# A change to a kernel

A Trainium2 kernel in Tile for eight cores. Each change is traced through the code before it is run; then its result is given, and at the end why.

## The inputs

From the reference program:

~~~python
kernel_name = 'mk_xattn_ffn_d1_seqx_r8_830582'
~~~

The reference program's inputs, by name, type and shape, before any split over the cores:

~~~text
x: bfloat16 [128, 64, 128]
ctx_1024: bfloat16 [128, 64, 128]
L0_xattn_Wq: bfloat16 [128, 128]
L0_xattn_bq: bfloat16 [128]
L0_xattn_Wk: bfloat16 [128, 128]
L0_xattn_bk: bfloat16 [128]
L0_xattn_Wv: bfloat16 [128, 128]
L0_xattn_bv: bfloat16 [128]
L0_xattn_Wo: bfloat16 [128, 128]
L0_xattn_bo: bfloat16 [128]
L0_ffn_weight: bfloat16 [128, 128]
L0_ffn_bias: bfloat16 [128]
L0_ffn_so_conv_w: bfloat16 [32, 4]
L0_ffn_so_conv_b: bfloat16 [32]
L0_ffn_so_gamma: bfloat16 [32]
L0_ffn_so_beta: bfloat16 [32]
L0_ffn_so_lin_w: bfloat16 [128, 32]
L0_ffn_so_lin_b: bfloat16 [128]
L0_ffn_si_conv_w: bfloat16 [32, 4]
L0_ffn_si_conv_b: bfloat16 [32]
L0_ffn_si_gamma: bfloat16 [32]
L0_ffn_si_beta: bfloat16 [32]
L0_ffn_si_lin_w: bfloat16 [128, 32]
L0_ffn_si_lin_b: bfloat16 [128]
~~~

## The kernel

This version passes the check below.

~~~python
import ml_dtypes
import numpy as np
from concourse import mybir
F32 = mybir.dt.float32
BF16 = mybir.dt.bfloat16
ACTF = mybir.ActivationFunctionType
ALU = mybir.AluOpType
AX = mybir.AxisListType
EPS = 1e-5
NEG = -3.0e38
SAFE = 1.0e30
LNEXP = "natural_log_exp_and_others"
def input_shard_spec():
    return {
        "x": (("core_a", "core_b", "hbm"), None, None),
        "ctx_1024": (("core_a", "core_b", "hbm"), None, None),
    }
def _const_bf16():
    ident = np.eye(128, dtype=np.float32)
    ones_row = np.zeros((128, 128), np.float32)
    ones_row[0] = 1.0
    return np.concatenate([ident, ones_row], axis=1).astype(ml_dtypes.bfloat16)
def _const_f32():
    d = np.arange(128)
    mq = ((d[:, None] // 8) % 4 == np.arange(4)[None, :]).astype(np.float32)
    mb = (d[:, None] // 64 == np.arange(2)[None, :]).astype(np.float32)
    mbr = ((d[:, None] // 32) % 2 == np.arange(2)[None, :]).astype(np.float32)
    m4 = (d[:, None] // 4 == np.arange(32)[None, :]).astype(np.float32)
    return np.concatenate([mq, mb, mbr, m4], axis=1)
def _const_late():
    d = np.arange(128)
    fold = (d[:, None] % 64 == d[None, :] % 64).astype(np.float32) / 16.0
    ident = np.eye(128, dtype=np.float32)
    one = np.ones((128, 128), np.float32)
    epsr = np.tile(np.array([[0.0, EPS / 8.0]], np.float32), (128, 8))
    return np.concatenate([fold, ident, one, epsr], axis=1)
def kernel(tc, ins, outs):
    nc = tc.nc
    x, ctx, out = ins["x"], ins["ctx_1024"], outs[0]
    groups = [list(range(8))]
    d_cb = nc.inline_tensor(_const_bf16(), name="d_cb")
    d_cf = nc.inline_tensor(_const_f32(), name="d_cf")
    d_cl = nc.inline_tensor(_const_late(), name="d_cl")
    PE = nc.tensor
    isq = 1.0 / float(np.sqrt(np.float32(8.0)))
    def row(n):
        return ins[n].rearrange("(o d) -> o d", o=1)
    with (
        tc.sbuf_pool(name="w", bufs=1) as wp,
        tc.sbuf_pool(name="big", bufs=1) as bp,
        tc.sbuf_pool(name="work", bufs=3) as kp,
        tc.psum_pool(name="ps", bufs=2) as pp,
    ):
        x_sb = bp.tile([128, 4, 2, 128], BF16, name="x_sb")
        c_sb = bp.tile([128, 8, 128], BF16, name="c_sb")
        cb = wp.tile([128, 256], BF16, name="cb")
        cf = wp.tile([128, 40], F32, name="cf")
        cl = wp.tile([128, 400], F32, name="cl")
        wq = [wp.tile([128, 128], BF16, name="w_" + n) for n in "qkvo"]
        wff = wp.tile([128, 128], BF16, name="wff")
        lin = wp.tile([128, 2, 2, 32], BF16, name="lin")
        rowsA = wp.tile([3, 128], BF16, name="rowsA")
        rowsB = wp.tile([4, 128], BF16, name="rowsB")
        biasb = wp.tile([128, 128], BF16, name="biasb")
        lrow = wp.tile([1, 512], BF16, name="lrow")
        every = wp.tile([128, 8, 2], F32, name="every")
        gath = bp.tile([128, 2, 8, 256], BF16, name="gath")
        gath3 = bp.tile([64, 4, 8, 256], BF16, name="gath3")
        xv = x.rearrange("(G b) (p tt) d -> G (b p) tt d", G=4, tt=2).rearrange("G p tt d -> p G tt d")
        cv = ctx.rearrange("(T b) k d -> T (b k) d", b=2).rearrange("T p d -> p T d")
        nc.scalar.dma_start(out=cb[:], in_=d_cb[:, :])
        nc.sync.dma_start(out=x_sb[:, 0:2, :, :], in_=xv[:, 0:2, :, :])
        xn = x.rearrange("(G b) s d -> G (b s) d", G=4).rearrange("G (tt p) d -> p G tt d", tt=2)
        nc.sync.dma_start(out=x_sb[:, 2, :, :], in_=xn[:, 2, :, :])
        nc.sync.dma_start(out=x_sb[:, 3, :, :], in_=xn[:, 3, :, :])
        nc.scalar.dma_start(out=c_sb[:, 0:4, :], in_=cv[:, 0:4, :])
        nc.sync.dma_start(out=wq[1][:], in_=ins["L0_xattn_Wk"][:, :])
        nc.sync.dma_start(out=wq[0][:], in_=ins["L0_xattn_Wq"][:, :])
        nc.sync.dma_start(out=cf[:], in_=d_cf[:, :])
        nc.sync.dma_start(out=wq[2][:], in_=ins["L0_xattn_Wv"][:, :])
        g = nc.gpsimd
        for i, n in enumerate(["bq", "bk", "bv"]):
            g.dma_start(out=rowsA[i : i + 1, :], in_=row("L0_xattn_" + n))
        nc.sync.dma_start(out=c_sb[:, 4:8, :], in_=cv[:, 4:8, :])
        nc.sync.dma_start(out=wq[3][:], in_=ins["L0_xattn_Wo"][:, :])
        for i, n in enumerate(["so", "si"]):
            g.dma_start(out=rowsB[0:1, i * 32 : i * 32 + 32], in_=row(f"L0_ffn_{n}_gamma"))
            g.dma_start(out=rowsB[1:2, i * 32 : i * 32 + 32], in_=row(f"L0_ffn_{n}_beta"))
            g.dma_start(out=rowsB[2 + i : 3 + i, :], in_=ins[f"L0_ffn_{n}_conv_w"].rearrange("(o g) f -> o (g f)", o=1))
        nc.sync.dma_start(out=lrow[:, 384:512], in_=row("L0_xattn_bo"))
        nc.sync.dma_start(out=cl[:], in_=d_cl[:, :])
        nc.sync.dma_start(out=wff[:], in_=ins["L0_ffn_weight"][:, :])
        for i, n in enumerate(["so", "si"]):
            nc.sync.dma_start(out=lin[:, 0, i, :], in_=ins[f"L0_ffn_{n}_lin_w"][:, :])
            nc.sync.dma_start(out=lrow[:, i * 128 : i * 128 + 128], in_=row(f"L0_ffn_{n}_lin_b"))
        nc.sync.dma_start(out=biasb[:], in_=row("L0_ffn_bias").broadcast_to([128, 128]))
        ident, ones1 = cb[:, 0:128], cb[0:1, 128:256]
        c_mq, c_mb, c_mbr, c_m4 = cf[:, 0:4], cf[:, 4:6], cf[:, 6:8], cf[:, 8:40]
        c_fold, c_idf, c_one1, c_eps = cl[:, 0:128], cl[:, 128:256], cl[0:1, 256:384], cl[0:1, 384:400]
        ET = mybir.EngineType
        with (
            tc.collective(replica_groups=groups, shared_outs=[every[:], gath[:], gath3[:]], sems=7) as cc,
            tc.manual_schedule(engines={ET.PE, ET.DVE, ET.Activation, ET.Pool}),
        ):
            V, A, P = nc.vector, nc.scalar, nc.gpsimd
            A.preload_act_table_set(LNEXP)
            warm = wp.tile([128, 128], BF16, name="warm")
            V.memset(warm[:], 0.0)
            xc_ps = pp.tile([128, 512], F32, name="xc_ps", tag="xc", bufs=1)
            def spin(n, t=None):
                for _ in range(n):
                    PE.matmul(xc_ps[:, 384:512] if t is None else t[:], warm[:], warm[:], start=True, stop=True)
            def late_spin():
                t = pp.tile([128, 128], F32, name="sp_ps", tag="sc", bufs=4)
                return lambda n: spin(n, t)
            spin(34)
            epsc = wp.tile([128, 1], F32, name="epsc")
            V.memset(epsc[:], EPS)
            onec = wp.tile([128, 1], BF16, name="onec")
            V.memset(onec[:], 1.0)
            half = wp.tile([128, 4], F32, name="half")
            V.memset(half[:], -0.5)
            st1 = bp.tile([128, 8, 6], F32, name="st1")
            mv1 = bp.tile([128, 8, 2], F32, name="mv1")
            rs1 = bp.tile([128, 8], F32, name="rs1")
            ve1 = bp.tile([128, 4], F32, name="ve1")
            xn1 = bp.tile([128, 8, 128], BF16, name="xn1")
            x8 = x_sb[:].rearrange("p a b d -> p (a b) d")
            wT = wp.tile([128, 4, 128], BF16, name="wT")
            ctxT = bp.tile([128, 8, 128], BF16, name="ctxT")
            kT = bp.tile([128, 1024], BF16, name="kT")
            vall = bp.tile([128, 8, 16, 2, 9], BF16, name="vall")
            xnT = bp.tile([128, 8, 128], BF16, name="xnT")
            qT = bp.tile([128, 1024], BF16, name="qT")
            qbd = bp.tile([128, 4, 1024], BF16, name="qbd")
            colsA = wp.tile([128, 3], F32, name="colsA")
            for b2 in range(2):
                P.tensor_copy(
                    vall[:, :, :, b2, 8].rearrange("p a b -> p (a b)"), c_mb[:, b2 : b2 + 1].broadcast_to([128, 128]))
            def rsqrt(o, var):
                A.activation(o, var, ACTF.Ln, bias=epsc[:])
                A.activation(o, o, ACTF.Exp, scale=-0.5)
            def stats1(r):
                for i in r:
                    V.bn_stats(st1[:, i, :], x8[:, i, :])
            def aggr1(r):
                for i in r:
                    V.bn_aggr(mv1[:, i, :], st1[:, i, :])
            def apply1(r):
                for i in r:
                    V.tensor_scalar(xn1[:, i, :], x8[:, i, :], mv1[:, i, 0:1], rs1[:, i : i + 1], ALU.subtract, ALU.mult)
            def wtr(i):
                t = pp.tile([128, 128], BF16, name="wT_ps", **({"tag": "av", "bufs": 1} if i == 3 else {"tag": "mm"}))
                PE.transpose(t[:], wq[i][:], ident)
                return lambda f=A.copy: f(wT[:, i, :], t[:])
            def ctx_tr(hf):
                t = pp.tile([128, 4, 128], BF16, name="t_ps", tag="mm")
                for i in range(4):
                    PE.transpose(t[:, i, :], c_sb[:, hf * 4 + i, :], ident)
                d = ctxT[:, hf * 4 : hf * 4 + 4, :]
                return (lambda: A.copy(d, t[:])) if hf == 0 else (lambda: V.tensor_copy(d, t[:]))
            def x_tr(hf):
                t = pp.tile([128, 4, 128], BF16, name="xt_ps", **({"tag": "av", "bufs": 1} if hf else {"tag": "mm"}))
                for i in range(4):
                    PE.transpose(t[:, i, :], xn1[:, hf * 4 + i, :], ident)
                return lambda: V.tensor_copy(xnT[:, hf * 4 : hf * 4 + 4, :], t[:])
            def k_proj(hf):
                t = pp.tile([128, 512], F32, name="k_ps", **({"tag": "sc", "bufs": 4} if hf == 0 else {"tag": "mm"}))
                PE.matmul(t[:], wT[:, 1, :], ctxT[:, hf * 4 : hf * 4 + 4, :], start=True, stop=True)
                return lambda: A.activation(kT[:, hf * 512 : hf * 512 + 512], t[:], ACTF.Identity, bias=colsA[:, 1:2])
            def v_proj(hf):
                t = pp.tile([128, 4, 128], F32, name="v_ps", tag="mm")
                for i in range(4):
                    PE.matmul(t[:, i, :], ctxT[:, hf * 4 + i, :], wT[:, 2, :], start=True, stop=True)
                src = t[:].rearrange("p t (h e) -> p t h e", e=8)
                d = vall[:, hf * 4 : hf * 4 + 4, :, :, :]
                return (
                    lambda: A.activation(d[:, :, :, 0, 0:8], src, ACTF.Copy, scale=c_mb[:, 0:1]),
                    lambda: V.tensor_scalar(d[:, :, :, 1, 0:8], src, c_mb[:, 1:2], None, ALU.mult),
                )
            def q_proj(G, n):
                t = pp.tile([128, 256 * n], F32, name="q_ps", **({"tag": "sc", "bufs": 4} if G < 2 else {"tag": "mm"}))
                for i in range(n):
                    src = xnT[:, (G + i) * 2 : (G + i) * 2 + 2, :]
                    PE.matmul(
                        t[:, i * 256 : i * 256 + 256], wT[:, 0, :],
                        src if G + i >= 2 else src.rearrange("d t p -> d p t"), start=True, stop=True)
                cs = slice(G * 256, (G + n) * 256)
                def ev():
                    if G in (0, 2):
                        V.tensor_scalar(qT[:, cs], t[:], colsA[:, 0:1], None, ALU.add)
                    else:
                        A.activation(qT[:, cs], t[:], ACTF.Identity, bias=colsA[:, 0:1])
                def mask(eng, js, g):
                    gs = slice(g * 256, g * 256 + 256)
                    for j in js:
                        if eng is A:
                            A.mul(qbd[:, j, gs], qT[:, gs], c_mq[:, j : j + 1])
                        else:
                            eng.tensor_scalar(qbd[:, j, gs], qT[:, gs], c_mq[:, j : j + 1], None, ALU.mult)
                return ev, mask
            oT = bp.tile([128, 4, 256], BF16, name="oT")
            rl4 = bp.tile([128, 4, 32], F32, name="rl4")
            mv2 = bp.tile([128, 4, 2, 2], F32, name="mv2")
            rs2 = bp.tile([128, 4, 2], F32, name="rs2")
            chk = bp.tile([128, 4, 32], BF16, name="chk")
            flag = wp.tile([1, 1], mybir.dt.int32, name="flag")
            xb = bp.tile([128, 4, 2, 128], F32, name="xb")
            x1 = bp.tile([128, 4, 2, 128], F32, name="x1")
            fx = bp.tile([128, 4, 2, 2, 128], BF16, name="fx")
            xn2T = bp.tile([128, 4, 2, 128], BF16, name="xn2T")
            bst = bp.tile([128, 2, 6], F32, name="bst")
            cmat = wp.tile([128, 2, 32], BF16, name="cmat")
            S = {}
            XC = [xc_ps, None]
            def scores(G, pair):
                for gq in pair:
                    S["sc", G, gq] = pp.tile([128, 512], F32, name="sc", tag="sc", bufs=4)
                for T2 in range(2):
                    for gq in pair:
                        for b2 in range(2):
                            c0 = G * 256 + T2 * 128 + b2 * 64
                            pr = slice(gq * 32, gq * 32 + 32)
                            PE.matmul(
                                S["sc", G, gq][b2 * 64 : b2 * 64 + 64, T2 * 256 : T2 * 256 + 256],
                                kT[pr, c0 : c0 + 64], qbd[pr, :, c0 : c0 + 64],
                                start=True, stop=True, tile_position=(gq * 32, b2 * 64))
            def ex(G, gq):
                pt = kp.tile([128, 2, 4, 64], BF16, name="pt", tag="pt", bufs=9)
                A.activation(pt[:].rearrange("p b c d -> p (b c d)"), S["sc", G, gq][:], ACTF.Exp, scale=isq)
                S["pt", G, gq] = pt
            def avmm(G, pair):
                if pair == QA:
                    S["av", G] = pp.tile(
                        [128, 2, 2, 8, 9], F32, name="av", **({"tag": "sc", "bufs": 4} if G == 3 else {"tag": "av", "bufs": 1}))
                for T2 in range(2):
                    for j in range(4):
                        for gq in pair:
                            h2, hp = gq // 2, (gq % 2) * 4 + j
                            PE.matmul(
                                S["av", G][h2 * 64 : h2 * 64 + 64, T2, :, hp, :], S["pt", G, gq][:, T2, j, :],
                                vall[:, G * 2 + T2, gq * 4 + j, :, :], start=True, stop=True,
                                tile_position=(0, h2 * 64))
            QA, QB = (0, 2), (1, 3)
            def norm_o(G):
                rl = rl4[:, G, :]
                o = kp.tile([128, 2, 2, 8, 8], BF16, name="o", tag="o")
                avv = S["av", G][:].rearrange("p a b c e -> p (a b c) e")
                V.reciprocal(rl, avv[:, :, 8])
                V.tensor_tensor(
                    o[:].rearrange("p a b c e -> p (a b c) e"), avv[:, :, 0:8],
                    rl.unsqueeze(2).broadcast_to([128, 32, 8]), ALU.mult)
                V.tensor_tensor(chk[:, G, :], rl, avv[:, :, 8], ALU.add)
                S["o", G] = o
            def otr(G):
                oT_ps = pp.tile([128, 256], F32, name="oT_ps", **({"tag": "sc", "bufs": 4} if G == 3 else {"tag": "mm"}))
                for T2 in range(2):
                    for b2 in range(2):
                        for h2 in range(2):
                            c0 = T2 * 128 + b2 * 64
                            PE.matmul(
                                oT_ps[h2 * 64 : h2 * 64 + 64, c0 : c0 + 64],
                                S["o", G][:, T2, b2, :, :].rearrange("p a b -> p (a b)"),
                                ident[:, h2 * 64 : h2 * 64 + 64], start=True, stop=True, tile_position=(0, h2 * 64))
                return lambda: A.copy(oT[:, G, :], oT_ps[:])
            def wo(G):
                t = pp.tile([128, 2, 128], F32, name="wo_ps", **({"tag": "sc", "bufs": 4} if G == 3 else {"tag": "mm"}))
                for tt in range(2):
                    src = oT[:, G, tt * 128 : tt * 128 + 128] if G >= 2 else (
                        oT[:, G, :].rearrange("p (a b) -> p a b", b=2)[:, :, tt])
                    PE.matmul(t[:, tt, :], src, wT[:, 3, :], start=True, stop=True)
                return lambda: V.tensor_tensor(x1[:, G, :, :], t[:], xb[:, G, :, :], ALU.add)
            def ln2a(G):
                ln2s(G)
                ln2g(G)
                ln2r(G)
            def ln2s(G):
                st = kp.tile([128, 2, 6], F32, name="st2", tag="st2")
                for i in range(2):
                    V.bn_stats(st[:, i, :], x1[:, G, i, :])
                S["st", G] = st
            def ln2g(G):
                for i in range(2):
                    V.bn_aggr(mv2[:, G, i, :], S["st", G][:, i, :])
            def ln2r(G):
                mv, rs = mv2[:, G, :, :], rs2[:, G, :]
                if G < 1:
                    ve = kp.tile([128, 2], F32, name="ve2", tag="ve2")
                    V.tensor_scalar(ve[:], mv[:, :, 1], EPS, None, ALU.add)
                    P.tensor_tensor(rs, ve[:], half[:, 0:2], ALU.pow)
                else:
                    rsqrt(rs, mv[:, :, 1])
            def ln2b(G):
                mv, rs = mv2[:, G, :, :], rs2[:, G, :]
                for i in range(2):
                    (V if G > 1 else P).tensor_scalar(
                        fx[:, G, i, 1, :], x1[:, G, i, :], mv[:, i, 0:1], rs[:, i : i + 1], ALU.subtract, ALU.mult)
            def x2tr(G):
                t = pp.tile([128, 2, 128], BF16, name="x2t_ps", **({"tag": "sc", "bufs": 4} if G == 2 else {"tag": "mm"}))
                for tt in range(2):
                    PE.transpose(t[:, tt, :], fx[:, G, tt, 1, :], ident)
                return lambda: A.copy(xn2T[:, G, :, :], t[:])
            def conv(G):
                hf = G // 2
                hs = slice(hf * 64, hf * 64 + 64)
                dst = XC[G % 2]
                PE.matmul(
                    dst[hs, 0:256], cmat[:].rearrange("p a b -> p (a b)"),
                    xn2T[:, G, :, :].rearrange("p a b -> p (a b)"), start=True, stop=True, tile_position=(0, hf * 64))
            def cstat(i):
                V.bn_stats(bst[:, i, :], XC[i][:, 0:256])
            stats1(range(0, 4))
            aggr1(range(0, 4))
            rsqrt(rs1[:, 0:4], mv1[:, 0:4, 1])
            ev_c0 = ctx_tr(0)
            ev_c0()
            stats1(range(4, 6))
            e1 = wtr(1)
            e1()
            e0 = wtr(0)
            e0()
            apply1(range(0, 4))
            stats1(range(6, 8))
            ev_x0 = x_tr(0)
            ca_ps = pp.tile([128, 3], BF16, name="ca_ps", tag="av", bufs=1)
            PE.transpose(ca_ps[:], rowsA[:], ident[0:3, 0:3])
            ev_x0()
            V.tensor_copy(colsA[:], ca_ps[:])
            ev_k0 = k_proj(0)
            ev_k0()
            ev_q0, mask0 = q_proj(0, 1)
            aggr1(range(4, 8))
            spin(4)
            e2 = wtr(2)
            spin(4)
            ev_q1, mask1 = q_proj(1, 1)
            ev_q0()
            mask0(V, (0, 1, 2), 0)
            mask0(A, (3,), 0)
            ev_q1()
            e2(V.tensor_copy)
            rsqrt(rs1[:, 4:8], mv1[:, 4:8, 1])
            spin(6)
            scores(0, QA)
            scores(0, QB)
            va, vb = v_proj(0)
            e3 = wtr(3)
            ev_c1 = ctx_tr(1)
            ex(0, 0)
            mask1(V, range(4), 1)
            e3(V.tensor_copy)
            apply1(range(4, 8))
            spin(8)
            ex(0, 2)
            va()
            vb()
            scores(1, QA)
            spin(3)
            ev_x1 = x_tr(1)
            spin(8)
            ex(0, 1)
            bvb = wp.tile([128, 128], BF16, name="bvb")
            P.tensor_copy(bvb[:], colsA[:, 2:3].broadcast_to([128, 128]))
            ev_x1()
            ev_c1()
            ex(0, 3)
            ev_q2, mask2 = q_proj(2, 2)
            ex(1, 0)
            scores(1, QB)
            ex(1, 2)
            ev_q2()
            mask2(V, range(4), 2)
            ev_k1 = k_proj(1)
            spin(7)
            ex(1, 1)
            P.tensor_copy(rowsB[0:2, 64:128], rowsB[0:2, 0:64])
            avmm(0, QA)
            bo_ps = pp.tile([128, 128], F32, name="bo_ps", tag="mm")
            PE.matmul(bo_ps[:], ones1, lrow[:, 384:512], start=True, stop=False)
            PE.matmul(bo_ps[:], bvb[:], wT[:, 3, :], start=False, stop=True)
            ev_k1()
            mask2(P, (0, 1), 3)
            bo2 = wp.tile([128, 128], F32, name="bo2")
            V.tensor_copy(bo2[:], bo_ps[:])
            spin(6)
            scores(2, QA)
            avmm(0, QB)
            norm_o(0)
            mask2(V, (2, 3), 3)
            ex(1, 3)
            va, vb = v_proj(1)
            for G in range(4):
                P.tensor_tensor(
                    xb[:, G, :, :], x_sb[:, G, :, :], bo2[:].unsqueeze(1).broadcast_to([128, 2, 128]), ALU.add)
            scores(2, QB)
            vb()
            ot = otr(0)
            avmm(1, QA)
            spin(4)
            scores(3, QA)
            avmm(1, QB)
            cb_ps = pp.tile([128, 4], BF16, name="cb_ps", tag="mm")
            PE.transpose(cb_ps[:], rowsB[:], ident[0:4, 0:4])
            colsB = wp.tile([128, 4], F32, name="colsB")
            V.tensor_copy(colsB[:], cb_ps[:])
            for br in range(2):
                P.tensor_scalar(cmat[:, br, :], c_m4, colsB[:, 2 + br : 3 + br], None, ALU.mult)
            ex(2, 0)
            ex(2, 2)
            ot()
            ex(2, 1)
            va()
            ex(2, 3)
            norm_o(1)
            spin(8)
            x1e = wo(0)
            x1e()
            scores(3, QB)
            ot = otr(1)
            ex(3, 0)
            ot()
            ex(3, 2)
            ln2a(0)
            spin(4)
            avmm(2, QA)
            spin(4)
            avmm(2, QB)
            ex(3, 1)
            ex(3, 3)
            avmm(3, QA)
            x1e = wo(1)
            norm_o(2)
            x1e()
            ln2b(0)
            spin(4)
            avmm(3, QB)
            ot = otr(2)
            ot()
            norm_o(3)
            spin(4)
            x1e2 = wo(2)
            x1e2()
            ln2s(1)
            ln2g(1)
            spin(3)
            ot = otr(3)
            ck_ps = pp.tile([1, 128], F32, name="ck_ps", tag="av", bufs=1)
            PE.matmul(ck_ps[:], onec[:], chk[:].rearrange("p a b -> p (a b)"), start=True, stop=True)
            ot()
            ln2r(1)
            ln2b(1)
            x1e3 = wo(3)
            cks = wp.tile([1, 1], F32, name="cks")
            V.tensor_reduce(cks[:], ck_ps[:], axis=AX.X, op=ALU.add)
            V.tensor_scalar(flag[:], cks[:], SAFE, None, ALU.is_le)
            x1e3()
            x2e = x2tr(0)
            x2e()
            spin(22)
            safe = nc.values_load(
                flag[:], engines=[ET.PE, ET.DVE, ET.Activation, ET.Pool, ET.SP], min_val=0, max_val=1)
            ln2a(3)
            ln2s(2)
            ln2g(2)
            with tc.If(safe == 1, preferred_fallthrough_block=False) as branch:
                pass
            with branch.Else():
                dq, dk, dv = (nc.dram_tensor("redo_" + n, [1024, 128], BF16) for n in "qkv")
                nc.sync.dma_start(out=dq[:, :].rearrange("t d -> d t"), in_=qT[:])
                nc.sync.dma_start(out=dk[:, :].rearrange("t d -> d t"), in_=kT[:])
                for t in range(8):
                    for b2 in range(2):
                        nc.sync.dma_start(
                            out=dv[t * 128 + b2 * 64 : t * 128 + b2 * 64 + 64, :].rearrange("k (h e) -> k h e", e=8),
                            in_=vall[b2 * 64 : b2 * 64 + 64, t, :, b2, 0:8])
                for t in range(8):
                    G, T2 = t // 2, t % 2
                    r0 = t * 128
                    qt = kp.tile([128, 128], BF16, name="qt", tag="qt", bufs=1)
                    kb = kp.tile([128, 64 * 128], BF16, name="kb", tag="kb", bufs=1)
                    vb = kp.tile([128, 64 * 128], BF16, name="vb", tag="vb", bufs=1)
                    nc.sync.dma_start(out=qt[:], in_=dq[r0 : r0 + 128, :])
                    for b2 in range(2):
                        rows = slice(r0 + b2 * 64, r0 + b2 * 64 + 64)
                        for d, src in ((kb, dk), (vb, dv)):
                            nc.sync.dma_start(
                                out=d[b2 * 64 : b2 * 64 + 64, :],
                                in_=src[rows, :].rearrange("(o k) d -> o (k d)", o=1).broadcast_to([64, 64 * 128]))
                    pr = kp.tile([128, 16, 64, 8], F32, name="pr", tag="pr", bufs=1)
                    P.tensor_tensor(
                        pr[:], kb[:].rearrange("p (k h e) -> p h k e", h=16, e=8),
                        qt[:].rearrange("p (h e) -> p h e", e=8).unsqueeze(2).broadcast_to([128, 16, 64, 8]), ALU.mult)
                    sc = kp.tile([128, 16, 64], F32, name="rsc", tag="rsc", bufs=1)
                    V.tensor_reduce(sc[:], pr[:], axis=AX.X, op=ALU.add)
                    rm = kp.tile([128, 2, 16], F32, name="rm", tag="rm", bufs=1)
                    V.tensor_reduce(rm[:, 0, :], sc[:], axis=AX.X, op=ALU.max)
                    P.tensor_tensor(sc[:], sc[:], rm[:, 0, :].unsqueeze(2).broadcast_to([128, 16, 64]), ALU.subtract)
                    A.activation(sc[:], sc[:], ACTF.Exp, scale=isq)
                    V.tensor_reduce(rm[:, 1, :], sc[:], axis=AX.X, op=ALU.add)
                    V.reciprocal(rm[:, 1, :], rm[:, 1, :])
                    pv = pr[:].rearrange("p a b c -> p (a b c)").rearrange("p (h e k) -> p h e k", e=8, k=64)
                    P.tensor_tensor(
                        pv, vb[:].rearrange("p (k h e) -> p h e k", h=16, e=8),
                        sc[:].unsqueeze(2).broadcast_to([128, 16, 8, 64]), ALU.mult)
                    oo = kp.tile([128, 16, 8], F32, name="oo", tag="oo", bufs=1)
                    V.tensor_reduce(oo[:], pv, axis=AX.X, op=ALU.add)
                    on = kp.tile([128, 16, 8], BF16, name="on", tag="on", bufs=1)
                    P.tensor_tensor(on[:], oo[:], rm[:, 1, :].unsqueeze(2).broadcast_to([128, 16, 8]), ALU.mult)
                    on_ps = pp.tile([128, 128], BF16, name="on_ps", tag="mm")
                    PE.transpose(on_ps[:], on[:].rearrange("p a b -> p (a b)"), ident)
                    A.copy(oT[:, G, T2 * 128 : T2 * 128 + 128], on_ps[:])
                    if T2:
                        wo(G)()
                        ln2a(G)
                        if G < 2:
                            ln2b(G)
                        if G < 1:
                            x2tr(G)()
            XC[1] = pp.tile([128, 512], F32, name="xc2_ps", tag="sc", bufs=4)
            ln2b(3)
            ln2r(2)
            ln2b(2)
            x1b = bp.tile([128, 4, 2, 128], BF16, name="x1b")
            def resid(G):
                P.tensor_tensor(
                    x1b[:, G, :, :], x1[:, G, :, :], biasb[:].unsqueeze(1).broadcast_to([128, 2, 128]), ALU.add)
            P.tensor_copy(lin[:, 1, :, :], lin[:, 0, :, :])
            resid(0)
            resid(1)
            x2e1 = x2tr(1)
            x2e1()
            conv(0)
            x2e3 = x2tr(3)
            x2e3()
            conv(1)
            x2e2 = x2tr(2)
            x2e2()
            A.preload_act_table(ACTF.Gelu)
            conv(3)
            cstat(1)
            conv(2)
            cstat(0)
            sp = late_spin()
            sp(10)
            pay = wp.tile([128, 2], F32, name="pay")
            V.bn_aggr(pay[:], bst[:].rearrange("p a b -> p (a b)"))
            V.scalar_tensor_tensor(pay[:, 1:2], pay[:, 0:1], pay[:, 0:1], pay[:, 1:2], ALU.mult, ALU.add)
            inc = cc.remote_dma_broadcast_einops(every[:], pay[:], remote_sem=cc.sems[6], repeat="R p f -> S p R f")
            cc.wait_inc(cc.sems[6], inc, acquire=[every[:]])
            lt_ps = pp.tile([128, 128], BF16, name="lt_ps", tag="mm")
            PE.transpose(lt_ps[:], lin[:].rearrange("c a b g -> c (a b g)"), ident)
            LIN = wp.tile([128, 2, 128], BF16, name="LIN")
            for br in range(2):
                V.tensor_scalar(LIN[:, br, :], lt_ps[:], c_mbr[:, br : br + 1], None, ALU.mult)
            resid(2)
            resid(3)
            def full(G):
                fu_ps = pp.tile([128, 2, 128], F32, name="fu_ps", tag="sc", bufs=4)
                for tt in range(2):
                    PE.matmul(fu_ps[:, tt, :], xn2T[:, G, tt, :], wff[:], start=True, stop=True)
                (V.tensor_copy if G == 0 else A.copy)(fx[:, G, :, 0, :], fu_ps[:])
            full(0)
            full(1)
            sp(4)
            s_ps = pp.tile([128, 8, 2], F32, name="s_ps", tag="av", bufs=1)
            s2 = s_ps[:].rearrange("p a b -> p (a b)")
            PE.matmul(s2, c_one1, c_eps, start=True, stop=False)
            PE.matmul(s2, c_fold, every[:].rearrange("p a b -> p (a b)"), start=False, stop=True)
            for G in range(2, 4):
                full(G)
            sp(16)
            sm = kp.tile([128, 2], F32, name="sm", tag="sm")
            V.tensor_reduce(sm[:], s_ps[:].rearrange("p r s -> p s r"), axis=AX.X, op=ALU.add)
            vv = kp.tile([128, 1], F32, name="vv", tag="vv")
            V.scalar_tensor_tensor(vv[:], sm[:, 0:1], sm[:, 0:1], sm[:, 1:2], ALU.mult, ALU.subtract)
            V.tensor_scalar(vv[:], vv[:], -1.0, EPS, ALU.mult, ALU.max)
            rstd = kp.tile([128, 1], F32, name="rstd", tag="rstd")
            P.tensor_tensor(rstd[:], vv[:], half[:, 0:1], ALU.pow)
            xg = bp.tile([128, 512], F32, name="xg")
            for i in range(2):
                V.tensor_scalar(
                    xg[:, i * 256 : i * 256 + 256], XC[i][:, 0:256], sm[:, 0:1], colsB[:, 0:1], ALU.subtract, ALU.mult)
            xa = bp.tile([128, 512], BF16, name="xa")
            def gelu(a, b):
                A.activation(xa[:, a:b], xg[:, a:b], ACTF.Gelu, bias=colsB[:, 1:2], scale=rstd[:])
            gelu(0, 128)
            gelu(128, 256)
            gelu(256, 512)
            A.preload_act_table_set(LNEXP)
            y = bp.tile([128, 2, 2, 128], BF16, name="y")
            y3 = bp.tile([64, 4, 256], BF16, name="y3")
            ov = out.rearrange("(R G b) (p t) d -> G (b p) R (t d)", R=8, G=4, t=2)
            ov3 = out.rearrange("(R G b) s d -> G R (b s) d", R=8, G=4).rearrange(
                "G R (tt p par) d -> G tt p R (par d)", tt=2, par=2)
            lgs = bp.tile([128, 8, 2, 128], F32, name="lgs")
            mx = bp.tile([128, 8, 2, 32], F32, name="mx")
            nm = bp.tile([128, 8, 2], F32, name="nm")
            ll = bp.tile([128, 8, 2], F32, name="ll")
            rl = bp.tile([128, 8, 2], F32, name="rl8")
            T = {}
            def logits(t):
                hf = t // 4
                c0 = (t % 4) * 128
                lg = pp.tile([128, 256], F32, name="lg", tag="sc", bufs=4)
                PE.matmul(lg[:], ones1, lrow[:, 0:256], start=True, stop=False)
                PE.matmul(
                    lg[:], xa[hf * 64 : hf * 64 + 64, c0 : c0 + 128],
                    LIN[hf * 64 : hf * 64 + 64, :, :].rearrange("p a b -> p (a b)"),
                    start=False, stop=True, tile_position=(hf * 64, 0))
                d = lgs[:, t, :, :].rearrange("p a b -> p (a b)")
                T["lg", t] = lg
                return lambda: A.copy(d, lg[:])
            def first(t, br):
                return T["lg", t][:, br * 128 : br * 128 + 128] if t < 2 else lgs[:, t, br, :]
            def vmax(t, r, brs=(1, 0)):
                for br in brs:
                    src = T["lg", t][:, br * 128 : br * 128 + 128] if t < 2 else lgs[:, t, br, :]
                    V.max(mx[:, t, br, r * 8 : r * 8 + 8], src if r == 0 else T["wk", t, br][:])
            def vrep(t, r, brs=(1, 0)):
                for br in brs:
                    if r == 0:
                        T["wk", t, br] = kp.tile([128, 128], F32, name="wk", tag="wk", bufs=4)
                    wk = T["wk", t, br]
                    V.match_replace(
                        wk[:], mx[:, t, br, r * 8 : r * 8 + 8], first(t, br) if r == 0 else wk[:], NEG)
            def exps(t):
                A.mul(nm[:, t, :], mx[:, t, :, 0], -1.0)
                e = kp.tile([128, 2, 128], F32, name="e", tag="e")
                for br in (1, 0):
                    A.activation(
                        e[:, br, :], lgs[:, t, br, :], ACTF.Exp, bias=nm[:, t, br : br + 1],
                        accum_out=ll[:, t, br : br + 1])
                A.activation(rl[:, t, :], ll[:, t, :], ACTF.Ln)
                A.activation(rl[:, t, :], rl[:, t, :], ACTF.Exp, scale=-1.0)
                T["e", t] = e
            def efm(t):
                ef = kp.tile([128, 2, 128], F32, name="ef", tag="ef")
                P.tensor_tensor(ef[:], T["e", t][:], fx[:, t // 2, t % 2, :, :], ALU.mult)
                T["ef", t] = ef
            def diag(t):
                dg = kp.tile([128, 2, 128], BF16, name="dg", tag="dg")
                for br in (1, 0):
                    A.mul(dg[:, br, :], ident, rl[:, t, br : br + 1])
                T["dg", t] = dg
            def gate_pool(t):
                gm = kp.tile([128, 2, 128], BF16, name="gm", tag="gm")
                mk = kp.tile([128, 2, 128], F32, name="mk", tag="mk")
                for br in (1, 0):
                    P.tensor_scalar(mk[:, br, :], lgs[:, t, br, :], mx[:, t, br, 31:32], None, ALU.is_ge)
                P.tensor_tensor(gm[:], mk[:], T["ef", t][:], ALU.mult)
                while todo:
                    todo.pop(0)()
                T["gm", t] = gm
                if t < 6:
                    efm(t + 2)
            todo = []
            def gate_dve(t, br):
                if br == 1:
                    T["gm", t] = kp.tile([128, 2, 128], BF16, name="gm", tag="gm")
                V.scalar_tensor_tensor(
                    T["gm", t][:, br, :], lgs[:, t, br, :], mx[:, t, br, 31:32], T["ef", t][:, br, :],
                    ALU.is_ge, ALU.mult)
            YT = [{"tag": "mm"}, {"tag": "av", "bufs": 1}, {"tag": "mm"}, {"tag": "xc", "bufs": 1}]
            def pre(t):
                G, tt = t // 2, t % 2
                last = G >= 2
                y_ps = pp.tile([64, 2, 128] if last else [128, 1, 128], F32, name="y_ps", **YT[t % 4])
                yp = [y_ps[:, par, :] for par in range(2 if last else 1)]
                if t == 7:
                    y_p1 = pp.tile([64, 128], F32, name="y_p1", tag="sc", bufs=4)
                    yp[1] = y_p1[:]
                for par in range(2 if last else 1):
                    sl = (lambda m: m.rearrange("p (a b) -> p a b", b=2)[:, :, par]) if last else (lambda m: m)
                    PE.matmul(yp[par], sl(ident), x1b[:, G, tt, :], start=par == 0 or t == 7, stop=False)
                T["y", t] = (y_ps, yp)
            def fin(t):
                G, tt = t // 2, t % 2
                gm, dg, (y_ps, yp) = T["gm", t], T["dg", t], T["y", t]
                last = G >= 2
                xt_ps = pp.tile([128, 128], F32, name="xst_ps", tag="sc", bufs=4)
                def acc(lhsT, rhs, stop=False):
                    for par in range(2 if last else 1):
                        w = lhsT.rearrange("p (a b) -> p a b", b=2)[:, :, par] if last else lhsT
                        PE.matmul(yp[par], w, rhs, start=False, stop=stop and (par == 1 or not last or t == 7))
                PE.matmul(xt_ps[:], gm[:, 1, :], dg[:, 1, :], start=True, stop=True)
                xsT = kp.tile([128, 128], BF16, name="xsT", tag="xsT")
                A.copy(xsT[:], xt_ps[:])
                acc(dg[:, 0, :], gm[:, 0, :])
                acc(xsT[:], wff[:], stop=True)
                if t == 7:
                    def ev():
                        V.tensor_copy(y3[:, 3, 0:128], yp[0])
                        A.copy(y3[:, 3, 128:256], yp[1])
                    return ev
                if last:
                    return lambda: A.copy(y3[:, t - 4, :].rearrange("p (a b) -> p a b", a=2), y_ps[:])
                return lambda: A.copy(y[:, G, tt, :], y_ps[:, 0, :])
            def send(G):
                inc = cc.remote_dma_broadcast_einops(
                    gath[:, G, :, :], y[:, G, :, :].rearrange("p a b -> p (a b)"), remote_sem=cc.sems[G],
                    repeat="R p f -> S p R f")
                cc.wait_inc(cc.sems[G], inc, acquire=[gath[:, G, :, :]])
                nc.sync.dma_start(out=ov[G], in_=gath[:, G, :, :])
            def send3(t):
                i, sem = t - 4, cc.sems[t - 2]
                inc = cc.remote_dma_broadcast_einops(
                    gath3[:, i, :, :], y3[:, i, :], remote_sem=sem, repeat="R p f -> S p R f")
                cc.wait_inc(sem, inc, acquire=[gath3[:, i, :, :]])
                nc.sync.dma_start(out=ov3[t // 2, t % 2], in_=gath3[:, i, :, :])
            cp0 = logits(0)
            vmax(0, 0)
            vrep(0, 0)
            cp1 = logits(1)
            cp0()
            exps(0)
            efm(0)
            pre(0)
            yev = {}
            for t in range(7):
                if t > 1:
                    vrep(t, 0)
                vmax(t, 1)
                if t == 0:
                    vmax(1, 0)
                    vrep(1, 0)
                    cp1()
                    logits(2)()
                else:
                    vmax(t + 1, 0)
                exps(t + 1)
                if t == 0:
                    efm(1)
                if t > 0:
                    gate_pool(t - 1)
                if t + 3 < 8:
                    logits(t + 3)()
                if t in (0, 6):
                    diag(t)
                if t == 5:
                    sp2 = late_spin()
                if 0 < t < 6:
                    yev[t - 1] = fin(t - 1)
                    diag(t)
                pre(t + 1)
                if 0 < t < 6:
                    yev[t - 1]()
                if t in (2, 4):
                    todo.append(lambda G=t // 2 - 1: send(G))
                if t == 5:
                    todo.append(lambda: send3(4))
                vrep(t, 1)
                vmax(t, 2)
                vrep(t, 2)
                vmax(t, 3, (1, 0) if t < 6 else (1,))
            sp2(14)
            vrep(7, 0, (1,))
            vmax(6, 3, (0,))
            yev[5] = fin(5)
            yev[5]()
            gate_dve(6, 1)
            mk6 = kp.tile([128, 128], F32, name="mk6")
            P.tensor_scalar(mk6[:], lgs[:, 6, 0, :], mx[:, 6, 0, 31:32], None, ALU.is_ge)
            P.tensor_tensor(T["gm", 6][:, 0, :], mk6[:], T["ef", 6][:, 0, :], ALU.mult)
            send3(5)
            yev[6] = fin(6)
            diag(7)
            yev[6]()
            send3(6)
            for r in range(1, 4):
                vmax(7, r, (1,))
                vrep(7, r - 1, (0,))
                if r < 3:
                    vrep(7, r, (1,))
                else:
                    gate_dve(7, 1)
                vmax(7, r, (0,))
            gate_dve(7, 0)
            fin(7)()
            send3(7)
~~~

## The check

Each version is built for the chip and then run in the instruction-level simulator with its race detector on. The run must end, and the outputs must be finite and agree with the reference within bounds. A version can fail by a data race, a semaphore race, a deadlock, NaN or inf, wrong values, a read of memory that it has not written, or a refusal by the build. The simulator fills memory that was never written with NaN and refuses most reads of bytes that still belong to an earlier tile. Tile gives a tile its slot at its first write; tiles of one tag take their slots in the order in which the code first writes them, while other ready work may be reordered; a deadlock over slots is found when the kernel is built. The race detector takes semaphore waits and drains, with what follows from them, as order. Queue order serves between TensorE's matmuls and transposes, except in the row-tile case below; on another engine it does not order a compute instruction's write after an earlier compute instruction's read, whatever the distance. It also counts as data races, when nothing orders them, two engines on one PSUM bank and 32-partition quadrant, reads included; two matmuls from different row tiles of one tiling mode into one bank and quadrant; and two Pool instructions in which different Q7 cores both read or both write the same 16 partitions, the cores being counted from each operand's start partition. A wait on an engine's compute instruction covers its earlier compute instructions. Most reads of SBUF or PSUM bytes last written under another tensor's name are refused, padding included.

## Change 1, to the kernel above

~~~diff
--- before.py
+++ after.py
@@ -226,7 +226,7 @@
                                 kT[pr, c0 : c0 + 64], qbd[pr, :, c0 : c0 + 64],
                                 start=True, stop=True, tile_position=(gq * 32, b2 * 64))
             def ex(G, gq):
-                pt = kp.tile([128, 2, 4, 64], BF16, name="pt", tag="pt", bufs=9)
+                pt = kp.tile([128, 2, 4, 64], BF16, name="pt", tag="pt", bufs=11)
                 A.activation(pt[:].rearrange("p b c d -> p (b c d)"), S["sc", G, gq][:], ACTF.Exp, scale=isq)
                 S["pt", G, gq] = pt
             def avmm(G, pair):
@@ -375,6 +375,7 @@
             ex(1, 1)
             P.tensor_copy(rowsB[0:2, 64:128], rowsB[0:2, 0:64])
             avmm(0, QA)
+            scores(2, QA)
             bo_ps = pp.tile([128, 128], F32, name="bo_ps", tag="mm")
             PE.matmul(bo_ps[:], ones1, lrow[:, 384:512], start=True, stop=False)
             PE.matmul(bo_ps[:], bvb[:], wT[:, 3, :], start=False, stop=True)
@@ -382,9 +383,8 @@
             mask2(P, (0, 1), 3)
             bo2 = wp.tile([128, 128], F32, name="bo2")
             V.tensor_copy(bo2[:], bo_ps[:])
-            spin(6)
-            scores(2, QA)
             avmm(0, QB)
+            scores(2, QB)
             norm_o(0)
             mask2(V, (2, 3), 3)
             ex(1, 3)
@@ -392,7 +392,6 @@
             for G in range(4):
                 P.tensor_tensor(
                     xb[:, G, :, :], x_sb[:, G, :, :], bo2[:].unsqueeze(1).broadcast_to([128, 2, 128]), ALU.add)
-            scores(2, QB)
             vb()
             ot = otr(0)
             avmm(1, QA)
@@ -407,10 +406,10 @@
                 P.tensor_scalar(cmat[:, br, :], c_m4, colsB[:, 2 + br : 3 + br], None, ALU.mult)
             ex(2, 0)
             ex(2, 2)
+            ex(2, 1)
             ot()
-            ex(2, 1)
+            ex(2, 3)
             va()
-            ex(2, 3)
             norm_o(1)
             spin(8)
             x1e = wo(0)
~~~

### Trace

1. Hunks in order.
 - `pt` goes from `bufs=9` to `bufs=11`: SBUF, tag `pt`.
 - `scores(2, QA)` moves up to directly after `avmm(0, QA)`: two `sc` PSUM slots, reads of `kT` and `qbd`.
 - `spin(6)` and the old `scores(2, QA)` go away: `xc_ps` columns 384:512.
 - `scores(2, QB)` moves up behind `avmm(0, QB)`, ahead of `ex(1, 3)`: two `sc` slots.
 - `ex(2, 1)` moves ahead of `ot()`, and `ex(2, 3)` ahead of `va()`: ACT order only.

2. `pt` slots. One tile is 2·4·64 BF16 = 1024 bytes per partition, so two more slots add 2 KiB. The growth is small. The first eight exponentials, G=0 and G=1, take eight slots of eleven; the ninth to eleventh need no release. More slots only remove waits.

3. `sc` slots for `scores(2, QA)`. Before it, `scores(1, QA)` and `scores(1, QB)` hold all four slots. The new tiles need the slots of sc(1,0) and sc(1,2), freed by `ex(1, 0)` and `ex(1, 2)`. Both stand earlier in ACT's order, and their inputs come from earlier matmuls. The slot wait closes.

4. Operands of `scores(2, QA)`. With G=2, `c0 = G * 256 + T2 * 128 + b2 * 64` gives 512, 576, 640, 704. The matmul reads `kT[pr, c0 : c0 + 64]` and `qbd[pr, :, c0 : c0 + 64]`, with pr 0:32 and 64:96. For `qbd`, columns 512:768 are written by `mask2(V, range(4), 2)`, where `gs` is 512:768 for j = 0..3. That call precedes `ev_k1 = k_proj(1)` in the code, so this operand is covered.

5. Who writes `kT` columns 512:768 before that read? `k_proj(0)` returns an evacuation to `kT[:, 0:512]`, run by `ev_k0()`. `k_proj(1)` issues its matmul at `ev_k1 = k_proj(1)`, but returns a lambda; the write to `kT[:, 512:1024]` happens only at the call `ev_k1()`. That call lies between the second and third hunks, directly after the two `bo_ps` matmuls, and is not moved. The new order is therefore `avmm(0, QA)`, `scores(2, QA)`, the `bo_ps` matmuls, `ev_k1()`. The read precedes the only write in traced order.

6. Could dependency tracking put the write first all the same? Dependencies follow the access history as the code traces it: at `scores(2, QA)` no writer of columns 512:768 exists, so no read-after-write edge is made. The later `ev_k1()` instead becomes a write after a read, and ACT waits for PE. PE and ACT are both under `manual_schedule`. No order delivers the data; the read is ordered before the write, so this is not an unordered race.

7. What do those bytes hold? `kT` is a `bp` tile with `bufs=1`, one name and one allocation; its upper half has no other writer. The simulator fills it with NaN. The first matmul of `scores(2, QA)` takes kT[0:32, 512:576] from never-written memory.

8. Consequence further on: NaN scores go through `ex(2, 0)` and `ex(2, 2)`, `avmm(2, QA)`, `norm_o(2)` and `chk`. The sum reaches `flag` through `is_le`; a NaN comparison would normally be false and select the redo branch, which reads a by-then complete `kT`. Thus the final outputs might even be finite. That does not remove the never-written read, which comes much earlier.

9. `scores(2, QB)`. It stands after `ev_k1()`, so its `kT` columns are written. Its slots need `ex(1, 1)`, earlier, and `ex(1, 3)`, later in the code. Does this cycle? `ex(1, 3)` on ACT follows `ev_k1()`, whose waits are `k_proj(1)` and the reads by `scores(2, QA)`, all earlier on PE. Its input sc(1,3) is from `scores(1, QB)`, and it has a free `pt` slot. ACT advances without PE, so no deadlock follows.

10. Removed `spin(6)` writes only warm-up results to `xc_ps`, which no consumer needs. `ex(2, 1)` before `ot()` needs `scores(2, QB)`, already issued; `ot()` then frees its `mm` tile later, but nothing that `ex(2, 1)` needs waits on it. `ex(2, 3)` before `va()` is the same kind of move, its input being sc(2,3). These close.

11. Weighing: one fault, certain on every schedule: `scores(2, QA)` reads kT[:, 512:768] before `ev_k1()` writes it. The forecast is a read of never-written memory; NaN on the way is the second reading of the same event.

Verdict before the run: it reads memory that it has not written, or goes out of bounds (chance of passing: 3 in 100).

### Result

The version read memory that it had not written, or went out of bounds.

~~~text
concourse.bass_interp.WorkerFailure: Worker process crashed during simulation: 1 (exit code 1), 2 (exit code 1), 3 (exit code 1), 4 (exit code 1), 5 (exit code 1), 6 (exit code 1), 7 (exit code 1), 8 (exit code 1)
Worker 1 raised RuntimeError: Attempt to read data for sbuf tensor kT_208 (id: 34) accessed memory that's uninitialized
(The other workers' errors are in this exception's `raised`, and on stderr.)
~~~

## Trying a fix

Step 5 already found this fault. The message names `kT_208`, an SBUF tensor, as uninitialized: `scores(2, QA)` reads `kT` columns 512:768 before `ev_k1()` writes 512:1024. A repair must trace that write first; moving `ev_k1()` up keeps the scores' early place.

~~~diff
--- before.py
+++ after.py
@@ -376,9 +376,9 @@
             P.tensor_copy(rowsB[0:2, 64:128], rowsB[0:2, 0:64])
             avmm(0, QA)
+            ev_k1()
             scores(2, QA)
             bo_ps = pp.tile([128, 128], F32, name="bo_ps", tag="mm")
             PE.matmul(bo_ps[:], ones1, lrow[:, 384:512], start=True, stop=False)
             PE.matmul(bo_ps[:], bvb[:], wT[:, 3, :], start=False, stop=True)
-            ev_k1()
             mask2(P, (0, 1), 3)
             bo2 = wp.tile([128, 128], F32, name="bo2")
~~~

The write of `kT` now precedes both G=2 reads, so PE waits for it. ACT keeps its order `ex(1, 1)`, `ev_k1()`, `ex(1, 3)`, and `k_proj(1)` stands earlier on PE, so no cycle arises. `scores(2, QB)` needs the slot that `ex(1, 3)` frees later in the code, which ACT reaches without it. The two extra `pt` slots cost 2 KiB per partition. A hidden slot or space fault is the remaining, small risk. Chance of passing: 90 in 100.

The patched version passed the check.

The run confirms that the moved `ev_k1()` is enough, and with it the rest of the change passes; the patched version was not run on a chip. The patch cures the fault. It gives up an overlap: on PE the `bo_ps` matmuls now queue behind scores that wait for that evacuation. Moving `scores(2, QA)` below the old `ev_k1()` call would also mend it, but gives up part of its early place.

## Why change 1 failed

The deciding rule comes from the code and the check: bytes that a matmul reads, as here, must be written before their first read, and Tile makes that read depend on a writer only if the write is traced first. Before the change, `scores(2, QA)` stood behind the call of the deferred evacuation, so Tile made PE wait for ACT there.

On a chip the first scores of G=2 would use leftover SBUF bytes. Whether the redo branch, which reads `kT` after it is complete, would mask this depends on those bytes (not run).

The trace in hindsight. The right cause was reached; steps 4 and 5 decided it, by treating the two operands separately and telling the matmul of `k_proj(1)` from its later evacuation.

Step 8 offered the flag and redo path as a guess about the final values; the run stopped before it and does not settle it. The patched version keeps the early `scores(2, QB)`, the eleven `pt` slots, the missing `spin(6)` and the exponential order, and passes, which agrees with steps 2, 9 and 10.

To carry over. When a call that reads a buffer is moved up past helpers that return a deferred evacuation, find where the returned lambda is called, not where the helper is, and check that this call still precedes the read for the exact columns.
